# A change to a kernel

A Trainium2 kernel in raw Bass. Each change is traced through the code before it is run; then its result is given, and at the end why.

## The inputs

From the reference program:

~~~python
kernel_name = 'mk_hybrid_d1_jaxref_r8_4ddf9f'
~~~

The reference program's inputs, by name, type and shape:

~~~text
L0_attn_a_x: float32 [8, 512, 128]
L0_attn_a_Wq: float32 [128, 128]
L0_attn_a_Wk: float32 [128, 128]
L0_attn_a_Wv: float32 [128, 128]
L0_attn_a_Wo: float32 [128, 128]
L0_attn_b_Wq: float32 [6, 128, 128]
L0_attn_b_bq: float32 [6, 128]
L0_attn_b_Wk: float32 [6, 128, 128]
L0_attn_b_bk: float32 [6, 128]
L0_attn_b_Wv: float32 [6, 128, 128]
L0_attn_b_bv: float32 [6, 128]
L0_attn_b_Wo: float32 [6, 128, 128]
L0_attn_b_bo: float32 [6, 128]
L0_attn_b_ln1_w: float32 [6, 128]
L0_attn_b_ln1_b: float32 [6, 128]
L0_attn_b_W1: float32 [6, 128, 512]
L0_attn_b_b1: float32 [6, 512]
L0_attn_b_W2: float32 [6, 512, 128]
L0_attn_b_b2: float32 [6, 128]
L0_attn_b_ln2_w: float32 [6, 128]
L0_attn_b_ln2_b: float32 [6, 128]
L0_attn_b_lnf_w: float32 [128]
L0_attn_b_lnf_b: float32 [128]
L0_ffn_w_gate: float32 [352, 128]
L0_ffn_w_up: float32 [352, 128]
L0_ffn_w_down: float32 [128, 352]
~~~

## The kernel

This version passes the check below. Parts that the changes do not touch are left out, as marked.

~~~python
from contextlib import ExitStack
import concourse.bass as bass
import numpy as np
from concourse import mybir
P = 128
F32 = mybir.dt.float32
F32R = mybir.dt.float32r
BF16 = mybir.dt.bfloat16
I32 = mybir.dt.int32
ALU = mybir.AluOpType
ACT = mybir.ActivationFunctionType
AX_X = mybir.AxisListType.X
BATCH, SEQ, D = 8, 512, 128
NT = SEQ // P
LAYERS, HEADS, DFF, INNER = 6, 16, 512, 352
HD = D // HEADS
ITEMS = LAYERS * BATCH
NCH = DFF // P
EPS_LN, EPS_ATTN = 1e-5, 1e-6
# ... lines 20 to 28 left out
SLOT = 32
# ... lines 30 to 45 left out
def constants():
# ... lines 47 to 55 left out
    for h in range(HEADS):
        g, s = divmod(h, GROUPS)
        for d in range(HD):
            for part in range(3):
                row = SLOT * s + HD * part + d
# ... lines 61 to 75 left out
class Sem:
    def __init__(self, handle, per, ahead):
        self.h, self.per, self.ahead = handle, per, ahead
    def now(self, t, k=None):
        return (t + self.ahead) * self.per + (self.per if k is None else k)
    def prev(self, t):
        return (t + self.ahead) * self.per
class Steps:
    def __init__(self, eng, handle):
        self.eng, self.h, self.base, self.it, self.n, self.k = eng, handle, 0, 0, 0, 0
    def enter(self, it, n):
        self.base += self.k
        self.it, self.n, self.k = it, n, 0
    def leave(self, times):
        assert self.k == self.n, (self.k, self.n)
        self.base += self.n * times
        self.it = self.n = self.k = 0
# ... lines 93 to 97 left out
def of_batch(tile, b):
    if isinstance(b, int):
        return tile[:, b, :]
    return tile[:, bass.ds(b, 1), :].rearrange("p o n -> p (o n)")
def tiles(ap):
    return ap.rearrange("p (t n) -> p t n", t=NT)
# ... lines 104 to 107 left out
def layers_kernel(nc, x, wq, wk, wv, wo, bwqkvo, bw1, bw2, bbias, bcols, brows, wgate, wup, wdown,
                  consts, out, stages="AFBG"):
    ctx = ExitStack()
    with ctx:
        def sb(name, shape, dt=F32):
            return ctx.enter_context(nc.sbuf_tensor(name, shape, dt))
        primed = []
        def sem(name, per=1, ahead=1):
            s = Sem(ctx.enter_context(nc.semaphore(name)), per, ahead)
            if ahead:
                primed.append(s)
            return s
        def plain(name):
            return ctx.enter_context(nc.semaphore(name))
        X = sb("X", [P, BATCH, SEQ])
        C = sb("C", [P, C_EXACT])
# ... lines 124 to 136 stand in the diff
        XSC = sb("XSC", [P, NT * XBLK])
        XIN = sb("XIN", [P, NT * XBLK])
        XF = sb("XF", [P, SEQ])
        PS = ctx.enter_context(nc.psum_tensor("PS", [P, 8, 512], F32))
# ... lines 141 to 144 left out
        prep = plain("prep")
# ... lines 146 to 153 stand in the diff
        wcopied = plain("wcopied")
        def stage_end(eng, n):
            eng.drain().then_inc(stage_done, 1)
            eng.wait_ge(stage_done, 5 * n)
        f = {
# ... lines 159 to 174 left out
            "added": sem("f_added"),
# ... lines 176 to 179 left out
        ROWS = sb("ROWS", [P, 4 * LAYERS + 2, P])
# ... lines 181 to 189 left out
        AXN = sb("AXN", [P, SEQ])
# ... lines 191 to 194 left out
        a = {
            "xn": sem("a_xn"),
# ... lines 197 to 210 left out
            "added": sem("a_added"),
# ... lines 212 to 236 left out
        KZ = shared("KZ", [P, GROUPS, GROUPS, SEQ], F32R)
        NMR = shared("NMR", [P, NT, P])
        PT = shared("PT", [P, GROUPS, PCOLS])
        VT = shared("VT", [P, NT, P])
        VX = shared("VX", [P, NT, HEADS, SLOT])
        OTS = shared("OTS", [P, SEQ])
        OTOK = shared("OTOK", [P, NT, P])
        OFEAT = shared("OFEAT", [P, SEQ])
        shared_memory.close()
        CE = shared("CE", [P, N_EXACT])
        XP = shared("XP", [P, SEQ])
        XT = shared("XT", [P, SEQ])
        HSC = shared("HSC", [P, NT * HBLK])
# ... lines 250 to 252 left out
        H = shared("H", [P, NT, INNER])
        HP = shared("HP", [P, NT, INNER])
        HR = shared("HR", [P, NT, INNER])
        shared_memory.close()
        XB = sb("XB", [P, BATCH, SEQ])
        W1S = sb("W1S", [P, DFF])
        BX = sb("BX", [P, SEQ])
        BXF = sb("BXF", [P, SEQ])
        WQS = sb("WQS", [P, P])
        EXQ = sb("EXQ", [P, SEQ])
        EXK = sb("EXK", [P, SEQ])
        KT = sb("KT", [P, NT, P])
        QF = sb("QF", [P, SEQ])
# ... lines 266 to 269 left out
        OF = sb("OF", [P, SEQ])
        RES = sb("RES", [P, SEQ])
        RES2 = sb("RES2", [P, SEQ])
        XH1 = sb("XH1", [P, SEQ])
        XH2 = sb("XH2", [P, SEQ])
        X1F = sb("X1F", [P, SEQ])
# ... lines 276 to 285 stand in the diff
            "x_turned": sem("b_x_turned", 1, 3),
# ... lines 287 to 321 left out
            "x_out": sem("b_x_out", 1, BATCH + 3),
# ... lines 323 to 325 left out
        def dve_scales(step, src, n, scale, inverse):
            step(nc.vector.tensor_reduce(scale, blocks(src), AX_X, ALU.max, apply_absolute_value=True))
            step(nc.vector.tensor_scalar(scale, scale, 1.0 / 6.0, 1e-12, ALU.mult, ALU.max))
            step(nc.vector.reciprocal(inverse, scale))
            return nc.vector.tensor_scalar(inverse, inverse, JUST_BELOW_1, None, ALU.mult)
        def dve_round(step, src, power, rounded):
            step(nc.vector.tensor_scalar(power.bitcast(I32), src.bitcast(I32), EXP_BITS, None, ALU.bitwise_and))
# ... lines 333 to 351 stand in the diff
                dve.wait_ge(f["x_scaled"].h, f["x_scaled"].now(t))
                dve_round(step, XN[:], XP[:], XT[:]).then_inc(f["x_rounded"].h, 1)
# ... lines 354 to 369 left out
            def residual(b, t):
# ... lines 371 to 397 stand in the diff
                pool.wait_ge(f[name + "_scales"].h, f[name + "_scales"].now(t, k))
                times(buf, inverse, n).then_inc(f[name + "_scaled"].h, 1)
            def quant(name, t, k, dst, src, scale, n):
                pool.wait_ge(f[name + "_rounded"].h, f[name + "_rounded"].now(t, k))
                nc.gpsimd.tensor_tensor(blocks(dst), blocks(src), over_block(scale, n), ALU.mult) \
                    .then_inc(f[name + "_quant"].h, 1)
# ... lines 404 to 423 stand in the diff
                act.wait_ge(f["x_turned"].h, f["x_turned"].now(t))
                nc.scalar.activation(XF[:], bank(0), ACT.Copy).then_inc(f["x_feat"].h, 1)
            def silu(t, i):
                act.wait_ge(f["gated"].h, f["gated"].now(t - 1, i + 1))
                act.wait_ge(f["gate_up"].h, f["gate_up"].now(t, i + 1))
                nc.scalar.activation(SG[:, i, :], bank(1 + 2 * (i % 2), INNER), ACT.Silu).then_inc(f["silu"].h, 1)
            def h_feat(t, i):
                act.wait_ge(f["down"].h, f["down"].now(t - 1, i + 1))
                act.wait_ge(f["h_turned"].h, f["h_turned"].now(t, i + 1))
                last = CHUNKS[-1][1]
                nc.scalar.activation(HF[:, i, 0:2 * P], bank(5 + i % 2, 2 * P), ACT.Copy)
                nc.scalar.activation(HF[0:last, i, 2 * P:3 * P], PS[0:last, 5 + i % 2, 2 * P:3 * P], ACT.Copy) \
                    .then_inc(f["h_feat"].h, 1)
            def slot(t, after):
                silu(t, 2)
                silu(t, 3)
                h_feat(t, 0)
                h_feat(t, 1)
                if after:
                    x_feat(t + 1)
                    silu(t + 1, 0)
                    silu(t + 1, 1)
                h_feat(t, 2)
                h_feat(t, 3)
            x_feat(first)
            silu(first, 0)
            silu(first, 1)
            with act.Fori(0, BATCH - 1) as b:
                slot(b + first, True)
            slot(first + BATCH - 1, False)
        def ffn_pe(pe, first):
            def x_turned(t):
                pe.wait_ge(f["x_feat"].h, f["x_feat"].prev(t))
# ... lines 457 to 473 left out
            def down(t, i):
                pe.wait_ge(f["h_feat"].h, f["h_feat"].now(t, i + 1))
                if i == 0:
                    pe.wait_ge(f["added"].h, f["added"].prev(t))
# ... lines 478 to 481 left out
            def slot(t, after):
                gate_up(t, 2)
                gate_up(t, 3)
                h_turned(t, 0)
                h_turned(t, 1)
                down(t, 0)
                down(t, 1)
                if after:
                    x_turned(t + 1)
                    gate_up(t + 1, 0)
                    gate_up(t + 1, 1)
                h_turned(t, 2)
                h_turned(t, 3)
                down(t, 2)
                down(t, 3)
            x_turned(first)
            gate_up(first, 0)
            gate_up(first, 1)
# ... lines 500 to 522 stand in the diff
        NMR_ROWS = NMR[:].rearrange("p t (s r) -> p t s r", r=SLOT)
        def attn_sync(sync):
            def spread(u, g):
                sync.wait_ge(a["kx"].h, a["kx"].now(u))
                sync.sem_inc(held, 1)
# ... lines 528 to 537 left out
        def attn_batches(eng, body, step=None, n=0):
# ... lines 539 to 546 left out
        def attn_pe(pe):
# ... lines 548 to 581 left out
            def mixed(u, g, n):
                pe.wait_ge(a["exps"].h, a["exps"].now(u))
                pe.wait_ge(a["v_ext"].h, a["v_ext"].now(n))
                pe.wait_ge(a["mix_copied"].h, a["mix_copied"].prev(u))
# ... lines 586 to 639 left out
            def body(n, first, last):
                for g in range(GROUPS):
# ... lines 642 to 644 left out
                    for pair in range(PAIRS):
                        for k in range(3):
# ... lines 647 to 649 left out
                            job = 3 * pair + k
# ... lines 651 to 717 left out
        def attn_act(act):
            def copy_out(made, t, dst, gives, scale=1.0):
                act.wait_ge(a[made].h, a[made].now(t))
                nc.scalar.activation(dst, bank(7), ACT.Copy, scale=scale).then_inc(a[gives].h, 1)
            def exps(u, pair, k):
                act.wait_ge(a["scores_t"].h, a["scores_t"].now(u, 3 * pair + k + 1))
                if pair == 0 and k == 0:
                    act.wait_ge(a["mixed"].h, a["mixed"].prev(u))
                two = slice(2 * pair, 2 * pair + 2)
                dst, src = {0: (PT[:, two, 0:512], PS[:, 3:5, :]),
                            1: (PT[:, two, 1024:PCOLS], PS[:, 5, :].rearrange("p (h n) -> p h n", h=2)),
                            2: (PT[:, two, 512:1024], PS[:, 3:5, :])}[k]
                nc.scalar.activation(dst, src, ACT.Exp).then_inc(a["exps"].h, 1)
            def mix_copied(u):
                act.wait_ge(a["mixed"].h, a["mixed"].now(u))
                act.wait_ge(a["mix_turned"].h, a["mix_turned"].prev(u))
# ... lines 734 to 736 left out
            def kx(u, g):
                act.wait_ge(a["kz"].h, a["kz"].prev(u))
                copy_out("k_slots", u, KX[:, g % 2, :], "kx")
            def xn_feat(n):
                act.wait_ge(a["v_proj"].h, a["v_proj"].prev(n))
                copy_out("xn_turned", n, AXF[:], "xn_feat")
            def v_tok(n):
                act.wait_ge(a["v_ext"].h, a["v_ext"].prev(n))
                copy_out("v_proj", n, VT[:].rearrange("p t f -> p (t f)"), "v_tok")
            def body(n, first, last):
                for g in range(GROUPS):
# ... lines 748 to 750 left out
                    for pair in range(PAIRS):
                        for k in range(3):
                            exps(u, pair, k)
                            job = 3 * pair + k
# ... lines 755 to 777 left out
            attn_batches(act, body)
# ... lines 779 to 792 stand in the diff
                nc.vector.scalar_tensor_tensor(QKHL[:, 2 * which + 1, :], bank(7), scale,
                                               QKHL[:, 2 * which, :].bitcast(F32), ALU.mult, ALU.subtract) \
                    .then_inc(a["qk"[which] + "_lo"].h, 1)
            def maxed(u, pair, k):
                dve.wait_ge(a["scores"].h, a["scores"].now(u, 3 * pair + k + 1))
                if pair == 0 and k == 0:
                    dve.wait_ge(a["neg_max"].h, a["neg_max"].prev(u))
# ... lines 800 to 804 left out
            def neg_max(u):
                dve.wait_ge(a["maxed"].h, a["maxed"].now(u))
                dve.wait_ge(a["max_turned"].h, a["max_turned"].prev(u))
# ... lines 808 to 811 left out
            def qxm(u, g):
                dve.wait_ge(a["max_turned"].h, a["max_turned"].now(u))
                dve.wait_ge(a["qx"].h, a["qx"].now(u))
                nc.vector.tensor_tensor(QXM[:, g, :], bank(7), QX[:, g, :].bitcast(F32), ALU.add).then_inc(a["qxm"].h, 1)
            def normed(u, g):
# ... lines 817 to 821 left out
                nc.vector.tensor_tensor(OTOK[:, :, SLOT * g:SLOT * (g + 1)].rearrange("p t (s d) -> p t s d", d=HD),
                                        turned[:, :, :, 0:HD], RSUM[:].unsqueeze(3).broadcast_to([P, NT, GROUPS, HD]),
                                        ALU.mult).then_inc(a["normed"].h, 1)
                dve.wait_ge(a["normed"].h, a["normed"].now(u))
            def added(n):
                dve.wait_ge(a["projected"].h, a["projected"].now(n))
                xs = of_batch(X[:], n)
                nc.vector.tensor_tensor(xs, xs, bank(7), ALU.add).then_inc(a["added"].h, 1)
            def body(n, first, last):
                for g in range(GROUPS):
                    u = GROUPS * n + g
                    some_after = not (last and g == GROUPS - 1)
                    for pair in range(PAIRS):
                        for k in range(3):
                            if some_after:
                                maxed(u + 1, pair, k)
# ... lines 838 to 843 stand in the diff
                                added(n - 1)
                            if g == 1 and not last:
                                if job == 3:
                                    low(n + 1, 0, HD ** -0.5)
                                if job == 4:
                                    low(n + 1, 1, 1.0)
# ... lines 850 to 855 stand in the diff
# ... lines 856 to 863 left out
        def attn_pool(pool):
            def v_ext(n):
                pool.wait_ge(a["v_tok"].h, a["v_tok"].now(n))
                pool.wait_ge(a["mixed"].h, a["mixed"].prev(GROUPS * n))
                pool.sem_inc(held, 1)
# ... lines 869 to 874 stand in the diff
# ... lines 875 to 877 left out
        def rows_of(kind, t):
            k = kind * LAYERS + t // BATCH
# ... lines 880 to 887 stand in the diff
            with eng.Fori(3, ITEMS) as t:
                if step:
                    step.enter(t - 3, n)
                slot(t, True, True, True, True)
# ... lines 892 to 896 left out
        def attnb_sync(sync):
            def head(t):
                sync.wait_ge(b["q_made"].h, b["q_made"].prev(t))
                sync.sem_inc(held, 1)
                sync.dma_start(WQS[:], bwqkvo[bass.ds(t // BATCH, 1), 0].rearrange("o i n -> i (o n)")) \
                    .then_inc(b["wq_loaded"].h, 16)
                sync.wait_ge(b["x_turned"].h, b["x_turned"].prev(t))
                sync.sem_inc(held, 1)
                sync.wait_ge(b["x_out"].h, b["x_out"].now(t - BATCH))
                sync.sem_inc(held, 1)
                sync.dma_start(BX[:], of_batch(XB[:], t % BATCH)).then_inc(b["x_loaded"].h, 16)
            def tail(u):
                sync.wait_ge(b["hidden"].h, b["hidden"].prev(u))
                sync.sem_inc(held, 1)
# ... lines 911 to 919 left out
        def attnb_pe(pe):
# ... lines 921 to 930 left out
            def slot(t, new, mix, rest, out):
                s, u = t - 1, t - 2
                if new:
                    pe.wait_ge(b["o_feat"].h, b["o_feat"].now(u))
                    pe.wait_ge(b["x_loaded"].h, b["x_loaded"].now(t))
                    turn(tiles(BX[:])).then_inc(b["x_turned"].h, 1)
# ... lines 937 to 965 left out
                if rest:
                    pe.wait_ge(b["ln1"].h, b["ln1"].now(u))
                    turn(tiles(XH1[:])).then_inc(b["x1_turned"].h, 1)
# ... lines 969 to 999 left out
        def attnb_act(act):
            def relu(u, c, k):
                act.wait_ge(b["hidden"].h, b["hidden"].now(u, c + 1))
                act.wait_ge(b["y"].h, b["y"].prev(u))
# ... lines 1004 to 1006 left out
            def slot(t, new, mix, rest, out):
                s, u = t - 1, t - 2
                if new:
                    act.wait_ge(b["x_turned"].h, b["x_turned"].now(t))
                    act.wait_ge(b["kv_made"].h, b["kv_made"].prev(t))
                    nc.scalar.activation(BXF[:], bank(0), ACT.Copy).then_inc(b["x_feat"].h, 1)
                    act.wait_ge(b["q_made"].h, b["q_made"].now(t))
                    act.wait_ge(b["q_elu"].h, b["q_elu"].prev(t))
                    nc.scalar.activation(EXQ[:], bank(1), ACT.Relu, scale=-1.0, bias=layer(BQN, t, 0)) \
                        .then_inc(b["q_min"].h, 1)
                    act.wait_ge(b["q_min"].h, b["q_min"].now(t))
                    nc.scalar.activation(EXQ[:], EXQ[:], ACT.Exp, scale=-1.0).then_inc(b["q_exp"].h, 1)
                    act.wait_ge(b["kv_made"].h, b["kv_made"].now(t))
                    act.wait_ge(b["k_elu"].h, b["k_elu"].prev(t))
                    nc.scalar.activation(EXK[:], KV4[:, :, 0:P], ACT.Relu, scale=-1.0).then_inc(b["k_min"].h, 1)
                if rest:
                    act.wait_ge(b["x1_turned"].h, b["x1_turned"].now(u))
                    act.wait_ge(b["hidden"].h, b["hidden"].prev(u))
                    nc.scalar.activation(X1F[:], bank(0), ACT.Identity, scale=layer(COLS, u, 0)[:, 0:1],
                                         bias=layer(COLS, u, 0)[:, 1:2]).then_inc(b["x1_feat"].h, 1)
                if new:
                    act.wait_ge(b["kv"].h, b["kv"].now(s))
                    nc.scalar.activation(VB[:, :, 0:P], KV4[:, :, P:2 * P], ACT.Copy).then_inc(b["v_copied"].h, 1)
                    act.wait_ge(b["k_min"].h, b["k_min"].now(t))
                    nc.scalar.activation(EXK[:], EXK[:], ACT.Exp, scale=-1.0).then_inc(b["k_exp"].h, 1)
                if rest:
                    for c, k in PIECES:
                        if c != 1:
                            relu(u, c, k)
                if mix:
                    act.wait_ge(b["o_turned"].h, b["o_turned"].now(s))
                    act.wait_ge(b["projected"].h, b["projected"].prev(s))
                    nc.scalar.activation(OF[:], bank(0), ACT.Copy).then_inc(b["o_feat"].h, 1)
# ... lines 1040 to 1056 stand in the diff
                s, u, w = t - 1, t - 2, t - 3
                if rest:
                    dve.wait_ge(b["projected"].h, b["projected"].now(u))
                    dve.wait_ge(b["ln1"].h, b["ln1"].prev(u))
                    nc.vector.tensor_tensor(RES[:], bank(4), of_batch(XB[:], u % BATCH), ALU.add) \
# ... lines 1062 to 1064 left out
                if mix:
                    dve.wait_ge(b["kv"].h, b["kv"].now(s))
                    dve.wait_ge(b["attended"].h, b["attended"].prev(s))
                    step(nc.vector.tensor_copy(KSUM[:], PS[:, 4, P:P + 1]))
                    nc.vector.tensor_tensor(KVM[:, 0:P], PS[:, 4, 0:P], C[:, C_BLOCKS:C_BLOCKS + P], ALU.mult)
                    nc.vector.tensor_scalar(KVM[:, P:P + HEADS], C[:, C_HEADOF:C_HEADOF + HEADS], KSUM[:], None,
                                            ALU.mult).then_inc(b["kv_masked"].h, 1)
                if rest:
                    dve.wait_ge(b["x1_turned"].h, b["x1_turned"].prev(u))
                    dve.wait_ge(b["x1_tok"].h, b["x1_tok"].prev(u))
                    normal("ln1", 0, u, XH1[:], RES[:])
                if out:
                    dve.wait_ge(b["y"].h, b["y"].now(w))
                    dve.wait_ge(b["x1_tok"].h, b["x1_tok"].now(w))
                    dve.wait_ge(b["ln2"].h, b["ln2"].prev(w))
# ... lines 1080 to 1083 left out
                if mix:
# ... lines 1085 to 1087 left out
                    dve.wait_ge(b["o_turned"].h, b["o_turned"].prev(s))
# ... lines 1089 to 1097 left out
                if rest:
                    dve.wait_ge(b["hidden"].h, b["hidden"].now(u, 2))
                    dve.wait_ge(b["y"].h, b["y"].prev(u))
                    nc.vector.tensor_scalar(HT[:, 1, :], bank(0), layer(COLS, u, 0)[:, 3:4], 0.0,
                                            ALU.add, ALU.max).then_inc(b["relu_dve"].h, 1)
                if new:
                    dve.wait_ge(b["k_exp"].h, b["k_exp"].now(t))
                    dve.wait_ge(b["kv"].h, b["kv"].now(s))
                    nc.vector.scalar_tensor_tensor(KT[:], K4, 1.0, EXK[:].rearrange("p (t n) -> p t n", t=NT),
                                                   ALU.add, ALU.max).then_inc(b["k_elu"].h, 1)
                if out:
                    dve.wait_ge(b["x_out"].h, b["x_out"].prev(w))
                    normal("ln2", 1, w, XH2[:], RES2[:])
# ... lines 1111 to 1120 stand in the diff
                return nc.gpsimd.tensor_tensor(tiles(dst), tiles(AFF[:]), per_token(rows_of(bias, t)), ALU.add)
            def slot(t, new, mix, rest, out):
                u, w = t - 2, t - 3
                if rest:
                    rstd("ln1", 0, u)
                    pool.wait_ge(b["ln1"].h, b["ln1"].now(u))
                    pool.wait_ge(b["y_added"].h, b["y_added"].now(u - 2))
                    pool.wait_ge(b["x_out"].h, b["x_out"].prev(u - 1))
                    affine(of_batch(X1T[:], u % 2), XH1[:], 0, 1, u, b["x1_mid"]).then_inc(b["x1_tok"].h, 1)
                if out:
                    rstd("ln2", 1, w)
                    pool.wait_ge(b["ln2"].h, b["ln2"].now(w))
# ... lines 1133 to 1161 stand in the diff
            for s in primed:
                sync.sem_inc(s.h, s.per * s.ahead)
            sync.dma_start(C[:], consts[:, 0:C_EXACT]).then_inc(loaded, 16)
            sync.dma_start(CE[:], consts[:, C_EXACT:C_ALL]).then_inc(loaded, 16)
            sync.dma_start(X[:].rearrange("p b (t f) -> p b t f", t=NT),
                           x.rearrange("b (t p) f -> p b t f", p=P)).then_inc(loaded, 16)
            for w, src in enumerate((wgate, wup)):
                for c, (c0, cn) in enumerate(CHUNKS):
                    sync.dma_start(Wraw[0:cn, (3 * w + c) * P:(3 * w + c + 1) * P], src[c0:c0 + cn, :]).then_inc(wq_loaded, 16)
            sync.dma_start(Wraw[:, 6 * P:6 * P + INNER], wdown).then_inc(wq_loaded, 16)
            sync.dma_start(BROW[:], bbias.rearrange("k l f -> (k l) f")).then_inc(loaded, 16)
            sync.dma_start(ROWS[:], brows.partition_broadcast(P)).then_inc(loaded, 16)
# ... lines 1174 to 1179 left out
            for k, w in enumerate((wq, wk, wv, wo)):
                sync.dma_start(tiles(AXN[:])[:, k, :], w).then_inc(raw_w, 16)
            sync.wait_ge(raw_w, 4 * 16)
            sync.wait_ge(bias_split, 1)
            for part in range(3):
                for k in range(5):
                    sync.dma_start(BIASW[part:part + 1, :, k * P:(k + 1) * P],
                                   BPART[k * LAYERS:(k + 1) * LAYERS, part, :]).then_inc(bias_laid, 16)
            sync.wait_ge(bias_laid, 15 * 16)
            sync.wait_ge(loaded, LOADS * 16)
# ... lines 1190 to 1197 stand in the diff
            if "F" in stages:
# ... lines 1199 to 1206 stand in the diff
            with sync.Fori(0, BATCH) as b_:
                if "G" in stages:
                    sync.wait_ge(f["added"].h, f["added"].now(b_ + (BATCH if "F" in stages else 0)))
                sync.dma_start(out[bass.ds(b_, 1)].rearrange("o (t p) f -> p (o t) f", p=P),
                               tiles(of_batch(X[:], b_))).then_inc(f["stored"], 16)
            sync.wait_ge(f["stored"], 16 * BATCH)
        @block.gpsimd
        def _(pool):
            pool.wait_ge(wscaled, 1)
            nc.gpsimd.tensor_tensor(blocks(Wraw), blocks(Wraw), over_block(flat(HF[:])[:, WBLK:2 * WBLK], WBLK), ALU.mult) \
                .then_inc(wquant, 1)
# ... lines 1218 to 1248 stand in the diff
            last = CHUNKS[-1][1]
            for w in range(2):
                nc.vector.memset(Wraw[last:P, (3 * w + 2) * P:(3 * w + 3) * P], 0.0)
            step(nc.vector.memset(neg_half[:], -0.5))
# ... lines 1253 to 1262 left out
            nc.vector.tensor_tensor(BPART[:, 2, :], brest, BPART[:, 1, :], ALU.subtract).then_inc(bias_split, 1)
# ... lines 1264 to 1268 left out
            dve.wait_ge(wq_loaded, 7 * 16)
# ... lines 1270 to 1306 stand in the diff
            pe.wait_ge(wquant, 2)
# ... lines 1308 to 1312 left out
            pe.wait_ge(raw_w, 4 * 16)
# ... lines 1314 to 1339 stand in the diff
            nc.scalar.activation(WT[:].rearrange("p k n -> p (k n)"), bank(3), ACT.Copy)
            for w in range(2):
# ... lines 1342 to 1371 stand in the diff
        "x": g["attn_a_x"], "wq": g["attn_a_Wq"], "wk": g["attn_a_Wk"], "wv": g["attn_a_Wv"], "wo": g["attn_a_Wo"],
# ... lines 1373 to 1395 left out
~~~

## The check

Each version is built for the chip and then run in the instruction-level simulator with its race detector on. The run must end, and the outputs must be finite and agree with the reference within bounds. A version can fail by a data race, a semaphore race, a deadlock, NaN or inf, wrong values, a read of memory that it has not written, or a refusal by the build. The simulator fills memory that was never written with NaN and refuses most reads of bytes that still belong to an earlier tile.

## Change 1, to the kernel above

~~~diff
--- before.py
+++ after.py
@@ -124,13 +124,12 @@
         CR = sb("CR", [P, N_EXACT], F32R)
         identb = sb("identb", [P, P], BF16)
         maskb = sb("maskb", [P, 2, P], BF16)
-        neg_half = sb("neg_half", [P, BATCH * NT])
+        neg_half = sb("neg_half", [P, NT])
         ident = C[:, C_IDENT:C_IDENT + P]
-        MV = sb("MV", [P, BATCH, NT, 2])
-        STATS = sb("STATS", [P, NT, 6])
-        MVT = sb("MVT", [P, NT, 2])
-        RSTD = sb("RSTD", [P, BATCH, NT])
-        VEPS = sb("VEPS", [P, BATCH * NT])
+        BSTATS = sb("BSTATS", [P, 4, NT, 6])
+        BMV = sb("BMV", [P, 4, NT, 2])
+        BVEPS = sb("BVEPS", [P, 4, NT])
+        RSB = sb("RSB", [P, 4, NT])
         WIN = sb("WIN", [P, 2, IPAD])
         WDN = sb("WDN", [P, 3, P])
         XN = sb("XN", [P, SEQ])
@@ -146,8 +145,14 @@
         stage_done = plain("stage_done")
         dve_step, pool_step, act_step = plain("dve_step"), plain("pool_step"), plain("act_step")
         held = plain("held")
-        stats_done = sem("stats_done", 1, 0)
-        rstd_done = sem("rstd_done", 1, 0)
+        in_stats = sem("in_stats")
+        in_rstd = sem("in_rstd")
+        mid_stats = sem("mid_stats")
+        mid_rstd = sem("mid_rstd")
+        mid_normal = sem("mid_normal")
+        mid_scaled = sem("mid_scaled")
+        mid_shifted = sem("mid_shifted")
+        x_ready = sem("x_ready")
         wscaled = plain("wscaled")
         wquant = plain("wquant")
         wturned = plain("wturned")
@@ -276,10 +281,6 @@
         X1T = sb("X1T", [P, 2, SEQ])
         AFF = sb("AFF", [P, SEQ])
         HT = sb("HT", [P, NCH, SEQ])
-        BSTATS = sb("BSTATS", [P, 2, NT, 6])
-        BMV = sb("BMV", [P, 2, NT, 2])
-        BVEPS = sb("BVEPS", [P, 2, NT])
-        RSB = sb("RSB", [P, 2, NT])
         b = {
             "x_loaded": sem("b_x_loaded", 16, 3),
             "w1_loaded": sem("b_w1_loaded", 16, 3),
@@ -333,19 +334,44 @@
             step(nc.vector.tensor_scalar(power, power, 1.0, ROUND_C, ALU.max, ALU.mult))
             step(nc.vector.tensor_tensor(rounded, power, src, ALU.add))
             return nc.vector.tensor_tensor(rounded, rounded, power, ALU.subtract)
+        def per_token(row):
+            return row.unsqueeze(1).broadcast_to([P, NT, P])
         def flat(ap):
             return ap.rearrange("p t n -> p (t n)")
         WCOLS = 6 * P + INNER
         WBLK = WCOLS // QBLK
         Wraw, Wpow, Wrnd = flat(H[:])[:, 0:WCOLS], flat(HP[:])[:, 0:WCOLS], flat(HR[:])[:, 0:WCOLS]
-        def ffn_dve(dve, step, first):
+        def token_stats(dve, step, k, src, done):
+            step(*[nc.vector.bn_stats(BSTATS[:, k, i, :], src[:, i * P:(i + 1) * P]) for i in range(NT)])
+            dve.sem_inc(held, 1)
+            step(*[nc.vector.bn_aggr(BMV[:, k, i, :], BSTATS[:, k, i, :]) for i in range(NT)])
+            nc.vector.tensor_scalar(BVEPS[:, k, :], BMV[:, k, :, 1], EPS_LN, None, ALU.add).then_inc(done.h, 1)
+        def token_rstd(pool, k, t, stats, done):
+            pool.wait_ge(stats.h, stats.now(t))
+            nc.gpsimd.tensor_tensor(RSB[:, k, :], BVEPS[:, k, :], neg_half[:], ALU.pow).then_inc(done.h, 1)
+        def token_normal(dve, k, t, rstd, dst, src):
+            dve.wait_ge(rstd.h, rstd.now(t))
+            for i in range(NT):
+                last = nc.vector.tensor_scalar(dst[:, i * P:(i + 1) * P], src[:, i * P:(i + 1) * P],
+                                               BMV[:, k, i, 0:1], RSB[:, k, i:i + 1], ALU.subtract, ALU.mult)
+            return last
+        def ffn_dve(dve, step, first, mid):
+            before_b, behind_b = mid == 0, mid == BATCH
+            inputs = first + BATCH
+            def in_norm(b):
+                if behind_b:
+                    dve.wait_ge(x_ready.h, x_ready.now(b))
+                token_stats(dve, step, 2, of_batch(X[:], b), in_stats)
+            def mid_norm(b):
+                if before_b:
+                    dve.wait_ge(f["added"].h, f["added"].now(b + first))
+                token_stats(dve, step, 3, of_batch((X if before_b else XB)[:], b), mid_stats)
+            def mid_out(b):
+                token_normal(dve, 3, b + mid, mid_rstd, of_batch(XB[:], b), of_batch((X if before_b else XB)[:], b)) \
+                    .then_inc(mid_normal.h, 1)
             def front_scales(b, t):
                 dve.wait_ge(f["x_turned"].h, f["x_turned"].prev(t))
-                ms, rs = of_batch(MV[:].rearrange("p b t s -> p b (t s)"), b), of_batch(RSTD[:], b)
-                xs = of_batch(X[:], b)
-                step(*[nc.vector.tensor_scalar(XN[:, i * P:(i + 1) * P], xs[:, i * P:(i + 1) * P],
-                                               ms[:, 2 * i:2 * i + 1], rs[:, i:i + 1],
-                                               ALU.subtract, ALU.mult) for i in range(NT)])
+                step(token_normal(dve, 2, b + inputs, in_rstd, XN[:], of_batch(X[:], b)))
                 dve.wait_ge(f["x_quant"].h, f["x_quant"].prev(t))
                 dve_scales(step, XN[:], NT * XBLK, XSC[:], XIN[:]).then_inc(f["x_scales"].h, 1)
             def front_round(t):
@@ -371,27 +397,62 @@
                 dve.wait_ge(f["down"].h, f["down"].now(t))
                 xs = of_batch(X[:], b)
                 nc.vector.tensor_tensor(xs, xs, bank(7), ALU.add).then_inc(f["added"].h, 1)
-            def slot(b, t, before, after):
+            def slot(b, t, before, after, after2):
+                if after:
+                    in_norm(b + 1)
+                if after2 and behind_b:
+                    mid_norm(b + 2)
                 hidden_scales(t, 0)
                 hidden_scales(t, 1)
                 if before:
                     residual(b - 1, t - 1)
+                    if before_b:
+                        mid_norm(b - 1)
                 if after:
                     front_scales(b + 1, t + 1)
+                if after2 and behind_b:
+                    mid_out(b + 2)
                 hidden_round(t, 0)
+                if before and before_b:
+                    mid_out(b - 1)
                 if after:
                     front_round(t + 1)
                 hidden_round(t, 1)
+            if behind_b:
+                for b in range(2):
+                    mid_norm(b)
+                    mid_out(b)
+            in_norm(0)
             front_scales(0, first)
             front_round(first)
-            slot(0, first, False, True)
-            with dve.Fori(1, BATCH - 1) as b:
+            slot(0, first, False, True, True)
+            with dve.Fori(1, BATCH - 2) as b:
                 step.enter(b - 1, FFN_DVE_STEPS)
-                slot(b, b + first, True, True)
-            step.leave(BATCH - 2)
-            slot(BATCH - 1, first + BATCH - 1, True, False)
+                slot(b, b + first, True, True, True)
+            step.leave(BATCH - 3)
+            slot(BATCH - 2, first + BATCH - 2, True, True, False)
+            slot(BATCH - 1, first + BATCH - 1, True, False, False)
             residual(BATCH - 1, first + BATCH - 1)
-        def ffn_pool(pool, first):
+            if before_b:
+                mid_norm(BATCH - 1)
+                mid_out(BATCH - 1)
+        def ffn_pool(pool, first, mid):
+            before_b, behind_b = mid == 0, mid == BATCH
+            inputs = first + BATCH
+            def in_root(b):
+                token_rstd(pool, 2, b + inputs, in_stats, in_rstd)
+            def mid_root(b):
+                token_rstd(pool, 3, b + mid, mid_stats, mid_rstd)
+            def attnb_added(b):
+                pool.wait_ge(mid_normal.h, mid_normal.now(b + mid))
+                xb, xs = of_batch(XB[:], b), of_batch(X[:], b)
+                nc.gpsimd.tensor_tensor(tiles(xb), tiles(xb), per_token(ROWS[:, 4 * LAYERS, :]), ALU.mult) \
+                    .then_inc(mid_scaled.h, 1)
+                pool.wait_ge(mid_scaled.h, mid_scaled.now(b))
+                nc.gpsimd.tensor_tensor(tiles(xb), tiles(xb), per_token(ROWS[:, 4 * LAYERS + 1, :]), ALU.add) \
+                    .then_inc(mid_shifted.h, 1)
+                pool.wait_ge(mid_shifted.h, mid_shifted.now(b))
+                nc.gpsimd.tensor_tensor(xs, xs, xb, ALU.add).then_inc(x_ready.h, 1)
             def times(buf, scale, n):
                 return nc.gpsimd.tensor_tensor(blocks(buf), blocks(buf), over_block(scale, n), ALU.mult)
             def scaled(name, t, k, buf, inverse, n):
@@ -404,20 +465,37 @@
             n = 2 * HBLK
             def h_part(buf, pair):
                 return flat(buf[:, 2 * pair:2 * pair + 2, :])
-            def slot(t, after):
+            def slot(b, t, before, after, after2):
+                if after:
+                    in_root(b + 1)
+                if after2 and behind_b:
+                    mid_root(b + 2)
                 for pair in range(2):
                     scaled("h", t, pair + 1, h_part(H, pair), HIN[:, pair * n:(pair + 1) * n], n)
+                if before and before_b:
+                    mid_root(b - 1)
                 if after:
                     scaled("x", t + 1, 1, XN[:], XIN[:], NT * XBLK)
                 quant("h", t, 1, h_part(H, 0), h_part(HR, 0), HSC[:, 0:n], n)
                 if after:
                     quant("x", t + 1, 1, XN[:], XT[:], XSC[:], NT * XBLK)
                 quant("h", t, 2, h_part(H, 1), h_part(HR, 1), HSC[:, n:2 * n], n)
+                if after2 and behind_b:
+                    attnb_added(b + 2)
+            if behind_b:
+                for b in range(2):
+                    mid_root(b)
+                    attnb_added(b)
+            in_root(0)
             scaled("x", first, 1, XN[:], XIN[:], NT * XBLK)
             quant("x", first, 1, XN[:], XT[:], XSC[:], NT * XBLK)
-            with pool.Fori(0, BATCH - 1) as b:
-                slot(b + first, True)
-            slot(first + BATCH - 1, False)
+            slot(0, first, False, True, True)
+            with pool.Fori(1, BATCH - 2) as b:
+                slot(b, b + first, True, True, True)
+            slot(BATCH - 2, first + BATCH - 2, True, True, False)
+            slot(BATCH - 1, first + BATCH - 1, True, False, False)
+            if before_b:
+                mid_root(BATCH - 1)
         def ffn_act(act, first):
             def x_feat(t):
                 act.wait_ge(f["gate_up"].h, f["gate_up"].prev(t))
@@ -500,23 +578,6 @@
             with pe.Fori(0, BATCH - 1) as b:
                 slot(b + first, True)
             slot(first + BATCH - 1, False)
-        def stats_dve(dve, step, n, src):
-            with dve.Fori(0, BATCH) as b:
-                step.enter(b, NT + NT + 1)
-                xs = of_batch(src, b)
-                step(*[nc.vector.bn_stats(STATS[:, i, :], xs[:, i * P:(i + 1) * P]) for i in range(NT)])
-                dve.sem_inc(held, 1)
-                step(*[nc.vector.bn_aggr(MVT[:, i, :], STATS[:, i, :]) for i in range(NT)])
-                step(nc.vector.tensor_copy(of_batch(MV[:].rearrange("p b t s -> p b (t s)"), b),
-                                           MVT[:].rearrange("p t s -> p (t s)")))
-            step.leave(BATCH)
-            nc.vector.tensor_scalar(VEPS[:], MV[:].rearrange("p b t s -> p (b t) s")[:, :, 1], EPS_LN, None, ALU.add) \
-                .then_inc(stats_done.h, 1)
-            dve.wait_ge(rstd_done.h, n)
-        def stats_pool(pool, n):
-            pool.wait_ge(stats_done.h, n)
-            nc.gpsimd.tensor_tensor(RSTD[:].rearrange("p b t -> p (b t)"), VEPS[:], neg_half[:], ALU.pow) \
-                .then_inc(rstd_done.h, 1)
         SEL = CR[:, 0:4 * GROUPS * P].rearrange("p (k g n) -> p k g n", k=4, g=GROUPS)
         FIX = CR[:, C_FIX - C_EXACT:C_BASE - C_EXACT].rearrange("p (k g n) -> p k g n", k=2, g=GROUPS)
         BASE = CR[:, C_BASE - C_EXACT:C_ALL - C_EXACT]
@@ -779,14 +840,11 @@
             mix_copied(GROUPS * BATCH - 1)
             copy_out("o_turned", BATCH - 1, OFEAT[:], "o_feat")
         def attn_dve(dve, step):
+            def xn_stats(n):
+                token_stats(dve, step, 2, of_batch(X[:], n), in_stats)
             def xn(n):
-                ms, rs = of_batch(MV[:].rearrange("p b t s -> p b (t s)"), n), of_batch(RSTD[:], n)
-                xs = of_batch(X[:], n)
                 dve.wait_ge(a["xn_turned"].h, a["xn_turned"].prev(n))
-                for i in range(NT):
-                    last = nc.vector.tensor_scalar(AXN[:, i * P:(i + 1) * P], xs[:, i * P:(i + 1) * P],
-                                                   ms[:, 2 * i:2 * i + 1], rs[:, i:i + 1], ALU.subtract, ALU.mult)
-                last.then_inc(a["xn"].h, 1)
+                token_normal(dve, 2, n, in_rstd, AXN[:], of_batch(X[:], n)).then_inc(a["xn"].h, 1)
             def low(n, which, scale):
                 hi = "qk"[which] + "_hi"
                 dve.wait_ge(a[hi].h, a[hi].now(n))
@@ -838,6 +896,8 @@
                             job = 3 * pair + k
                             if job == 0 and not (first and g == 0):
                                 normed(u - 1, (g - 1) % GROUPS)
+                            if g == 0 and job == 1 and not last:
+                                xn_stats(n + 1)
                             if g == 0 and job == 3 and not last:
                                 xn(n + 1)
                             if g == 0 and job == 4 and not first:
@@ -850,6 +910,7 @@
                     if some_after:
                         neg_max(u + 1)
                         qxm(u + 1, (g + 1) % GROUPS)
+            xn_stats(0)
             xn(0)
             low(0, 0, HD ** -0.5)
             low(0, 1, 1.0)
@@ -869,6 +930,7 @@
                 nc.gpsimd.tensor_copy(VX[:, :, :, 0:HD], VT[:].rearrange("p t (h d) -> p t h d", d=HD)) \
                     .then_inc(a["v_ext"].h, 1)
             with pool.Fori(0, BATCH) as n:
+                token_rstd(pool, 2, n, in_stats, in_rstd)
                 v_ext(n)
         def layer(tile, t, n):
             k = t // BATCH
@@ -880,8 +942,6 @@
             if isinstance(k, int):
                 return ROWS[:, k, :]
             return ROWS[:, bass.ds(k, 1), :].rearrange("p o n -> p (o n)")
-        def per_token(row):
-            return row.unsqueeze(1).broadcast_to([P, NT, P])
         def attnb_slots(eng, slot, step=None, n=0):
             for t in range(3):
                 slot(t, True, t >= 1, t >= 2, False)
@@ -1040,17 +1100,9 @@
             attnb_slots(act, slot)
         def attnb_dve(dve, step):
             def stats(kind, k, src):
-                step(*[nc.vector.bn_stats(BSTATS[:, k, i, :], src[:, i * P:(i + 1) * P]) for i in range(NT)])
-                dve.sem_inc(held, 1)
-                step(*[nc.vector.bn_aggr(BMV[:, k, i, :], BSTATS[:, k, i, :]) for i in range(NT)])
-                nc.vector.tensor_scalar(BVEPS[:, k, :], BMV[:, k, :, 1], EPS_LN, None, ALU.add) \
-                    .then_inc(b[kind + "_stats"].h, 1)
+                token_stats(dve, step, k, src, b[kind + "_stats"])
             def normal(kind, k, u, dst, src):
-                dve.wait_ge(b[kind + "_rstd"].h, b[kind + "_rstd"].now(u))
-                for i in range(NT):
-                    last = nc.vector.tensor_scalar(dst[:, i * P:(i + 1) * P], src[:, i * P:(i + 1) * P],
-                                                   BMV[:, k, i, 0:1], RSB[:, k, i:i + 1], ALU.subtract, ALU.mult)
-                last.then_inc(b[kind].h, 1)
+                token_normal(dve, k, u, b[kind + "_rstd"], dst, src).then_inc(b[kind].h, 1)
             NUM4 = PS[:, 6:8, :].rearrange("p b (i n) -> p (b i) n", i=2)
             K4 = PS[:, 2:4, :].rearrange("p b (i n) -> p (b i) n", i=2)[:, :, 0:P]
             def slot(t, new, mix, rest, out):
@@ -1111,10 +1163,7 @@
             attnb_slots(dve, slot, step, ATTNB_DVE_STEPS)
         def attnb_pool(pool):
             def rstd(kind, k, u):
-                pool.wait_ge(b[kind + "_stats"].h, b[kind + "_stats"].now(u))
-                pool.wait_ge(b[kind].h, b[kind].prev(u))
-                nc.gpsimd.tensor_tensor(RSB[:, k, :], BVEPS[:, k, :], neg_half[:, 0:NT], ALU.pow) \
-                    .then_inc(b[kind + "_rstd"].h, 1)
+                token_rstd(pool, k, u, b[kind + "_stats"], b[kind + "_rstd"])
             def affine(dst, src, w, bias, t, mid):
                 nc.gpsimd.tensor_tensor(tiles(AFF[:]), tiles(src), per_token(rows_of(w, t)), ALU.mult).then_inc(mid.h, 1)
                 pool.wait_ge(mid.h, mid.now(t))
@@ -1133,29 +1182,6 @@
                     pool.wait_ge(b["x1_tok"].h, b["x1_tok"].now(u) if rest else b["x1_tok"].now(w))
                     affine(of_batch(XB[:], w % BATCH), XH2[:], 2, 3, w, b["x_mid"]).then_inc(b["x_out"].h, 1)
             attnb_slots(pool, slot)
-        def attnb_first_dve(dve, step, n):
-            stats_dve(dve, step, n, X[:])
-            normal_dve(dve, step, X[:], XB[:])
-        def attnb_last_dve(dve, step, n):
-            stats_dve(dve, step, n, XB[:])
-            normal_dve(dve, step, XB[:], XB[:])
-        def normal_dve(dve, step, src, dst):
-            with dve.Fori(0, BATCH) as b_:
-                step.enter(b_, NT)
-                ms, rs = of_batch(MV[:].rearrange("p b t s -> p b (t s)"), b_), of_batch(RSTD[:], b_)
-                xs, ys = of_batch(src, b_), of_batch(dst, b_)
-                step(*[nc.vector.tensor_scalar(ys[:, i * P:(i + 1) * P], xs[:, i * P:(i + 1) * P],
-                                               ms[:, 2 * i:2 * i + 1], rs[:, i:i + 1], ALU.subtract, ALU.mult)
-                       for i in range(NT)])
-            step.leave(BATCH)
-        def final_affine_dve(dve, step):
-            with dve.Fori(0, BATCH) as b_:
-                step.enter(b_, 3)
-                xb, xs = of_batch(XB[:], b_), of_batch(X[:], b_)
-                step(nc.vector.tensor_tensor(tiles(xb), tiles(xb), per_token(ROWS[:, 4 * LAYERS, :]), ALU.mult))
-                step(nc.vector.tensor_tensor(xb, xb, xs, ALU.add))
-                step(nc.vector.tensor_tensor(tiles(xs), tiles(xb), per_token(ROWS[:, 4 * LAYERS + 1, :]), ALU.add))
-            step.leave(BATCH)
         block = ctx.enter_context(nc.Block())
         @block.sync
         def _(sync):
@@ -1190,8 +1216,6 @@
             n = 1
             stage_end(sync, n)
             if "A" in stages:
-                n += 1
-                stage_end(sync, n)
                 attn_sync(sync)
                 n += 1
                 stage_end(sync, n)
@@ -1199,8 +1223,6 @@
                 n += 1
                 stage_end(sync, n)
             if "B" in stages:
-                n += 1
-                stage_end(sync, n)
                 attnb_sync(sync)
                 n += 1
                 stage_end(sync, n)
@@ -1218,31 +1240,22 @@
             pool.wait_ge(wscaled, 2)
             nc.gpsimd.tensor_tensor(blocks(Wraw), blocks(Wrnd), over_block(flat(HF[:])[:, 0:WBLK], WBLK), ALU.mult) \
                 .then_inc(wquant, 1)
-            n, m, first = 1, 0, 0
+            n = 1
             stage_end(pool, n)
             if "A" in stages:
-                stats_pool(pool, m + 1)
-                m, n = m + 1, n + 1
-                stage_end(pool, n)
                 attn_pool(pool)
                 n += 1
                 stage_end(pool, n)
             if "F" in stages:
-                stats_pool(pool, m + 1)
-                ffn_pool(pool, first)
-                m, n, first = m + 1, n + 1, BATCH
+                ffn_pool(pool, 0, 0)
+                n += 1
                 stage_end(pool, n)
             if "B" in stages:
-                stats_pool(pool, m + 1)
-                n += 1
-                stage_end(pool, n)
                 attnb_pool(pool)
-                stats_pool(pool, m + 2)
-                m, n = m + 2, n + 1
+                n += 1
                 stage_end(pool, n)
             if "G" in stages:
-                stats_pool(pool, m + 1)
-                ffn_pool(pool, first)
+                ffn_pool(pool, BATCH, BATCH)
         @block.vector
         def _(dve):
             step = Steps(dve, dve_step)
@@ -1270,37 +1283,26 @@
             dve_scales(step, Wraw, WBLK, flat(HF[:])[:, 0:WBLK], flat(HF[:])[:, WBLK:2 * WBLK]).then_inc(wscaled, 1)
             dve.wait_ge(wquant, 1)
             dve_round(step, Wraw, Wpow, Wrnd).then_inc(wscaled, 1)
-            n, m, first = 1, 0, 0
+            n = 1
             stage_end(dve, n)
             if "A" in stages:
                 nc.vector.memset(KZ[:].bitcast(I32), 0)
                 nc.vector.memset(NMR[:], 0.0)
                 step(nc.vector.memset(VX[:], 0.0))
                 nc.vector.memset(VX[:, :, :, HD:HD + 1], 1.0)
-                stats_dve(dve, step, m + 1, X[:])
-                m, n = m + 1, n + 1
-                stage_end(dve, n)
                 attn_dve(dve, step)
                 n += 1
                 stage_end(dve, n)
             if "F" in stages:
-                stats_dve(dve, step, m + 1, X[:])
-                ffn_dve(dve, step, first)
-                m, n, first = m + 1, n + 1, BATCH
+                ffn_dve(dve, step, 0, 0)
+                n += 1
                 stage_end(dve, n)
             if "B" in stages:
-                attnb_first_dve(dve, step, m + 1)
-                n += 1
-                stage_end(dve, n)
                 attnb_dve(dve, step)
-                dve.wait_ge(b["x_out"].h, b["x_out"].now(ITEMS - 1))
-                attnb_last_dve(dve, step, m + 2)
-                final_affine_dve(dve, step)
-                m, n = m + 2, n + 1
+                n += 1
                 stage_end(dve, n)
             if "G" in stages:
-                stats_dve(dve, step, m + 1, X[:])
-                ffn_dve(dve, step, first)
+                ffn_dve(dve, step, BATCH, BATCH)
         @block.tensor
         def _(pe):
             pe.wait_ge(loaded, LOADS * 16)
@@ -1314,26 +1316,22 @@
             for k in range(4):
                 last = nc.tensor.transpose(PS[:, 3, k * P:(k + 1) * P], AXN[:, k * P:(k + 1) * P], ident)
             last.then_inc(wturned, 1)
-            n, first = 1, 0
+            n = 1
             stage_end(pe, n)
             if "A" in stages:
-                n += 1
-                stage_end(pe, n)
                 attn_pe(pe)
                 n += 1
                 stage_end(pe, n)
             if "F" in stages:
-                ffn_pe(pe, first)
-                n, first = n + 1, BATCH
+                ffn_pe(pe, 0)
+                n += 1
                 stage_end(pe, n)
             if "B" in stages:
-                n += 1
-                stage_end(pe, n)
                 attnb_pe(pe)
                 n += 1
                 stage_end(pe, n)
             if "G" in stages:
-                ffn_pe(pe, first)
+                ffn_pe(pe, BATCH)
         @block.scalar
         def _(act):
             act.wait_ge(wturned, 1)
@@ -1342,30 +1340,26 @@
                 nc.scalar.activation(WIN[:, w, :], bank(w, IPAD), ACT.Copy)
             for c, (c0, cn) in enumerate(CHUNKS):
                 nc.scalar.activation(WDN[0:cn, c, :], PS[0:cn, 2, c * P:(c + 1) * P], ACT.Copy)
-            n, first = 1, 0
+            n = 1
             stage_end(act, n)
             if "A" in stages:
-                n += 1
-                stage_end(act, n)
                 attn_act(act)
                 n += 1
                 stage_end(act, n)
             if "F" in stages:
-                ffn_act(act, first)
-                n, first = n + 1, BATCH
+                ffn_act(act, 0)
+                n += 1
                 stage_end(act, n)
             if "B" in stages:
-                n += 1
-                stage_end(act, n)
                 attnb_act(act)
                 n += 1
                 stage_end(act, n)
             if "G" in stages:
-                ffn_act(act, first)
-FFN_DVE_STEPS = 22
+                ffn_act(act, BATCH)
+FFN_DVE_STEPS = 35
 ATTNB_DVE_STEPS = 19
 LOADS = 13
-ATTN_DVE_STEPS = 8
+ATTN_DVE_STEPS = 16
 def arrays(**given):
     g = {name.removeprefix("L0_"): np.asarray(a) for name, a in given.items()}
     laid = {
~~~

### Trace

1. Hunks in order.
- `neg_half` shrinks to [P, NT]. MV, STATS, MVT, RSTD and VEPS go. BSTATS, BMV, BVEPS and RSB grow to four slots and move up beside the persistent `sb` tensors.
- `stats_done` and `rstd_done` become eight `sem(...)` objects.
- `token_stats`, `token_rstd` and `token_normal` are added, and `per_token` moves up.
- `ffn_dve` and `ffn_pool` take `mid`. They normalise X per batch (k=2), write XB in F (k=3), and normalise and add XB in G.
- `stats_dve`, `stats_pool`, `attnb_first_dve`, `attnb_last_dve`, `normal_dve` and `final_affine_dve` go.
- `attn_dve` gets `xn_stats`, and `attn_pool` gets `token_rstd`.
- The attnb `rstd` loses its wait on `b[kind].prev(u)`.
- Two stage barriers go on every engine. FFN_DVE_STEPS becomes 35 and ATTN_DVE_STEPS 16.

2. Do the counts fit? The old FFN body has 4 (normalise) + 3 (x scales) + 6 (h scales) + 3 + 6 (rounds) = 22. The new one has `step(token_normal(...))` as 1, so 19, plus 8 for `in_norm` and 8 for one `mid_norm` (at b-1 in F, at b+2 in G): 35. The loop `Fori(1, BATCH - 2)` runs b=1..5, five trips, and `leave(BATCH - 3)` is 5. For attention, 8 + 8 = 16. All agree.

3. Semaphore values. `in_stats` is primed to 1, and `now(t)` = t+2. A uses t=0..7, F uses `inputs`=8 so 8..15, G uses 16..23. `mid_stats`, `mid_rstd` and `mid_normal` take 0..7 in F and 8..15 in G. `mid_scaled`, `mid_shifted` and `x_ready` run only in G with b=0..7. Each has one incrementing engine besides the priming, which precedes the first barrier. These close.

4. Is RSB overwritten while the Vector engine reads it, now that the `b[kind].prev(u)` wait is gone? Pool waits `stats.now(t)`; that increment comes from a Vector instruction issued after the previous `token_normal` of the same k. The Trainium skill's PSUM page calls the Vector queue strict FIFO, and stepped instructions stand between. In the other direction, BVEPS is rewritten only after `dve.wait_ge(rstd.h, rstd.now(t))` of the previous trip, so Pool's read is over. `bn_aggr` reads BSTATS and the VEPS add reads BMV behind `step`. Closed.

5. Attention without its barrier after the memsets. KZ, NMR and VX are memset, then `xn_stats(0)` and `xn(0)` follow on the same queue. The DMA into KZ waits `a["kx"].now(u)`, which descends from `xn`; Pool's VX copy waits `v_tok`, which does too. Ordered.
Does Pool's order hang? `token_rstd(n+1)` stands behind `v_ext(n)`, which needs `mixed.prev(4n)`; the Vector engine has passed `normed(4n-1)` at job 0 before `xn(n+1)` at job 3. The place of `v_proj(n)` on PE is left out, so this is not charged.

6. F loop. Slot 0: `in_norm(1)`, scales, `front_scales(1)`. Slot 1: `in_norm(2)`, residual(0), `mid_norm(0)`, `front_scales(2)`, `hidden_round(t,0)`, `mid_out(0)`. Pool in slot 1: `in_root(2)`, both h scalings, `mid_root(0)`, x scaling, quants. Each Pool wait is met by an earlier Vector step. Slot 7 has `mid_out(6)`, then residual(7), `mid_norm(7)`, `mid_out(7)`, matched by `mid_root(7)`. No cycle.

7. G loop. The prologue handles b=0,1 on both engines. Slot b: `in_norm(b+1)` waits `x_ready.now(b+1)`, supplied by the prologue for b=0 and by slot b-1's `attnb_added(b+1)` later. `after2` ends at slot 5 with b+2=7. X[b] is added before its statistics. The result X + (XB·w + bias) matches the old order up to rounding. No cycle.

8. Who owns XB's bytes in F and G? The allocations read: `shared_memory.close()`, then `CE = shared("CE", [P, N_EXACT])`, `XP`, `XT`, `HSC`, ..., `H`, `HP`, `HR`, then `shared_memory.close()` and `XB = sb("XB", [P, BATCH, SEQ])`. A tensor's space is released when its context exits, so the second close frees the FFN group and XB, the first tensor after it, takes that group's start. The definition of `shared` is left out, but its two closes have no other evident use. Before the change XB was written only after F's `stage_end`, and `final_affine_dve` consumed it before G, so the overlay was harmless. BSTATS stood behind that same close and is moved out; XB stays.

9. Bytes. XB covers 8·512·4 = 16384 per partition from the base. CE lies first and is dead after preparation. From the printed slices, SEL is 4·4·128 = 2048 columns; FIX has 2·4·n, 1024 at n=128; BASE is the rest. With BASE of 128 to 512 columns, CE is 12800 to 14336 bytes. XP then spans 12800..14848 or 14336..16384, inside XB[6] (12288..14336) or XB[7] (14336..16384). CE would need 4096 columns to cover XB entirely; the constants themselves are left out.

10. Does F survive the overlay? `mid_out(6)` and `mid_out(7)` come after `front_round(7)` in slot 6, so XP is already dead, and XT's last quant precedes the down results. HSC begins past 16384 for these sizes. F would survive.

11. Does G? The old B values in XB[6] and XB[7] must last until `mid_norm(6)` in slot 4 and `mid_norm(7)` in slot 5. The prologue's `front_round(first)` runs `dve_round(step, XN[:], XP[:], XT[:])`, which writes XP before slot 0. Slots 0 to 4 write it again. `mid_norm(7)` and `mid_out(7)` then normalise the rounding powers in place of batch 7's layer output, and `attnb_added(7)` adds that to X[7].

12. Would that appear as a race? The XP writes and the `mid_norm` and `mid_out` reads share the Vector queue with the waits of `step` between them, and Pool's `attnb_added(7)` follows `hidden_round(t,1)` through the second h quant, so after `front_round`. Stage barriers separate B from G. The clobber is ordered, and the bytes are finite.

13. Weighing. Counts, semaphores, Pool roots and loop ends close. The riskiest access is XB living through G's rounding scratch; no printed line separates them, and the previous stage boundaries were what protected XB. The remaining doubt is CE's unseen width. The forecast is finite but wrong output in the last batches.

Verdict before the run: it gives wrong values (chance of passing: 36 in 100).

### Result

The version read memory that it had not written, or went out of bounds.

~~~text
RuntimeError: Attempt to read data for sbuf tensor XB (id: 61) accessed memory that's potentially conflicting with
  - XP (line 236, 
~~~

## Trying a fix

Steps 8 to 11 found this fault. The message, cut after `XP (line 236,`, names `XB` as the tensor read and `XP` as the conflicting one. `XB` needs bytes apart from the FFN group; allocating it between the two groups leaves only attention's dead tensors beneath it.

~~~diff
--- before.py
+++ after.py
@@ -249,4 +249,5 @@
         OFEAT = shared("OFEAT", [P, SEQ])
         shared_memory.close()
+        XB = sb("XB", [P, BATCH, SEQ])
         CE = shared("CE", [P, N_EXACT])
         XP = shared("XP", [P, SEQ])
@@ -260,5 +261,4 @@
         HR = shared("HR", [P, NT, INNER])
         shared_memory.close()
-        XB = sb("XB", [P, BATCH, SEQ])
         W1S = sb("W1S", [P, DFF])
         BX = sb("BX", [P, SEQ])
~~~

The FFN group now starts above `XB`, so `XP` no longer meets it in F or G. Attention still overlaps `XB`, but F writes it only after the barrier. The FFN group's end rises by 16384 bytes per partition; likely it stays below the attention group's. Tensors after `XB` keep their places. A left-out preparation scratch tensor, or Pool's unseen order against `v_proj` in attention, could still fail; the balance favours a pass. Chance of passing: 83 in 100.

The patched version passed the check.

The run confirms that allocating `XB` below the FFN group passes the check; the patched version was not run on a chip. The patch cures the fault: those buffers no longer share bytes, and no wait is added. It gives up the reuse of the FFN group's space for `XB`. Allocating `XB` beside `BSTATS` would also separate them, but attention's group would then start 16384 bytes per partition higher. The definition of `shared` is left out, so the layout rests on step 8's reading and on the message. The forecast's group sizes are guesses at left-out lines, and the run measured no total.

## Why change 1 failed

The deciding rule is the check's own statement: the simulator refuses most reads of bytes that still belong to an earlier tile. Before the change, `attnb_last_dve` and `final_affine_dve` used up XB before G's stage boundary, so the FFN scratch could reuse its bytes.

By the code a chip would be harmed (not run): whichever batch of XB lies under XP, some XP write falls between its last write and its read. Any batch from 2 to 7 under XP would be hit in G; the 2048 columns of SEL alone make CE 8192 bytes, so XP cannot lie under batches 0 and 1.

The trace in hindsight. Steps 8 to 11 reached the cause; step 13 misjudged how it fails. Step 12 closed with "The clobber is ordered, and the bytes are finite", asking only whether a race would show; step 13 carried that to wrong values and assumed that the run would reach the output comparison. Step 11 had already named the read that the printed check refuses: `mid_norm` of XB after `dve_round` wrote XP. By step 9's sizes that read is met during G, before any output is compared.

Step 9 also misplaces one case. With CE of 12800 bytes, XP at 12800..14848 is not inside XB[6]: it straddles XB[6] and XB[7], whose boundary is 14336. In that case `mid_norm(6)` in slot 4 would be the first refused read, not `mid_norm(7)`. The end of step 11 is also wrong: in slot 5 `front_round(t + 1)` follows `mid_out(7)` and, by step 12's own order, precedes `attnb_added(7)`. Where XP lies under XB[7], `attnb_added(7)` would therefore take fresh rounding powers, not normalised ones. The trace named no second fault, and the patched version, which only moves XB, met none in the check.

To carry over. When a change extends a buffer's life into a stage whose scratch shares its bytes, check from the allocation order which bytes they share, and whether the scratch writes them before the new last read. In this simulator most reads of bytes that another tensor wrote last are refused, ordered or not, before wrong values can be compared.
